# A change to a kernel

A Trainium2 kernel in raw Bass. Each change is traced through the code before it is run; then its result is given, and at the end why.

## The inputs

From the reference program:

~~~python
kernel_name = 'mk_decoder_preln_d1_seqx_r8_92bb44'
~~~

The reference program's inputs, by name, type and shape:

~~~text
x: float32 [8, 256, 256]
ctx_1024: float32 [8, 64, 128]
mask_BxS2_bf1: bool [8, 64]
L0_attn_weight_qkv: float32 [3072, 256]
L0_attn_weight_proj: float32 [256, 2048]
L0_xattn_Wq: float32 [256, 2048]
L0_xattn_Wk: float32 [128, 1024]
L0_xattn_Wv: float32 [128, 1024]
L0_xattn_Wo: float32 [2048, 256]
L0_ffn_gate_kernel: float32 [256, 8]
L0_ffn_w0_kernel: float32 [8, 256, 512]
L0_ffn_w1_kernel: float32 [8, 256, 512]
L0_ffn_wo_kernel: float32 [8, 512, 256]
~~~

## The kernel

This version passes the check below. Parts that the changes do not touch are left out, as marked.

~~~python
import math
from contextlib import ExitStack
import concourse.bass as bass
from concourse import mybir
F32 = mybir.dt.float32
F32R = mybir.dt.float32r
BF16 = mybir.dt.bfloat16
I32 = mybir.dt.int32
U8 = mybir.dt.uint8
ALU = mybir.AluOpType
ACT = mybir.ActivationFunctionType
AX_X = mybir.AxisListType.X
P = 128
# ... lines 14 to 41 left out
def self_attention(nc, cm, w_qkv, w_proj):
    S, HID, NT, D, HC = cm.S, cm.HID, cm.NT, P, cm.HC
    NH = w_proj.shape[1]
    NKV = (w_qkv.shape[2] // D - NH) // 2
    QPG = NH // NKV
    PAIRS, TP, TT = cm.PAIRS, cm.TP, cm.TT
    SCALE = float(D) ** -0.5
    UNITS = 2 * NH
    GROUPS = UNITS // QPG
# ... lines 51 to 54 left out
    x_all, ident, bank = cm.x_all, cm.ident, cm.bank
# ... lines 56 to 70 left out
    WqkvT = wide.split("WqkvT", [P, HC, (NH + 2 * NKV) * D])
# ... lines 72 to 78 left out
    xnT = high_end.split("xnT", [P, HC, TP])
# ... lines 80 to 86 left out
    part = {n: WqkvT[:, :, at] for n, at in zip(("k", "q0", "v", "q1", "q2", "q3"), qkv)}
    part.update({"p%d" % i: WprojT[:, at, :] for i, at in enumerate(proj)})
# ... lines 89 to 92 left out
    staged = {n: slots[i].rearrange("p (a b) -> p a b", a=part[n].hi.shape[1]) for i, n in enumerate(PIECES)}
# ... lines 94 to 106 left out
    first = [(("xt", 0, 0), "q"), (("xt", 0, 1), "t"), (("k", 0, 0), "o0"), (("q", 0, 0, 0), "o1"),
# ... lines 108 to 120 left out
    def late_fills_at(s):
# ... lines 122 to 128 left out
        if p + 1 < PAIRS and u == 24:
            return [("xt", p + 1, 0), ("xt", p + 1, 1)]
# ... lines 131 to 148 left out
    for s in range(STEPS):
# ... lines 150 to 158 left out
        for name in late_fills_at(s):
            banks.use("o1" if name == ("xt", name[1], 0) else "o0", name)
    def dst_of(name):
        what = name[0]
        if what == "xt":
# ... lines 164 to 174 left out
    with nc.Block() as block:
        @block.sync
        def _(sp):
            sp.dma_start(x_all[:, 0:TT, :], x_v[:, 0:TT, :]).then_inc(x_loaded, 16)
            for n in PIECES:
                sp.dma_start(staged[n], view[n]).then_inc(w_loaded[n], 16)
            sp.dma_start(x_all[:, TT:, :], x_v[:, TT:, :]).then_inc(x_rest_loaded, 16)
            sp.wait_ge(w_lo, len(PIECES))
            cm.load_cross_inputs(sp)
            sp.wait_ge(nobody_made, 2)
            sp.dma_start(cm.slots.rearrange("(n p) r -> p n r", p=P),
                         nobody[:].unsqueeze(1).to_broadcast([P, cm.slots.shape[0] // P, cm.ROW]))\
                .then_inc(cm.cleared, 16)
            sp.dma_start(cm.out[NT * P:, :], nobody[:, 0:HID]).then_inc(cm.cleared, 16)
            last = ("xt", PAIRS - 1, 1)
            sp.wait_ge(full[banks.bank(last)], banks.count(last))
            cm.load_cross_keys(sp)
# ... lines 192 to 223 left out
        def _(act):
# ... lines 225 to 232 left out
            def split_hi(n):
                act.wait_ge(w_loaded[n], 16)
                act.activation(part[n].hi, staged[n], ACT.Copy).then_inc(w_hi, 1)
# ... lines 236 to 267 left out
        def _(dve):
# ... lines 269 to 279 left out
            def split_lo(n):
                dve.wait_ge(w_hi, next(splits) + 1)
                dve.tensor_tensor(part[n].lo, staged[n], part[n].hi.bitcast(F32), ALU.subtract).then_inc(w_lo, 1)
            def stats(p, t):
                dve.bn_stats(ln_stats[:, t, :], x_all[:, p * TT + t, :]).then_inc(stats_done, 1)
# ... lines 285 to 290 left out
            def normalize(p, t):
                dve.wait_ge(rstd_ready, p + 1)
                dve.tensor_scalar(xn[:, t, :], x_all[:, p * TT + t, :], ln_mv[:, t, 0:1], ln_rstd[:, t:t + 1],
# ... lines 294 to 297 left out
            def residual(p, b):
                dve.wait_ge(y_full[b], p + 1)
                xt = x_all[:, p * TT + 2 * b:p * TT + 2 * b + 2, :]
                dve.tensor_tensor(xt, bank[("y0", "y1")[b]][:].rearrange("p (t k) -> p t k", t=2), xt, ALU.add)\
# ... lines 302 to 354 left out
        def _(pe):
# ... lines 356 to 367 left out
            def fill(name):
# ... lines 369 to 371 left out
                if what == "xt":
# ... lines 373 to 375 left out
                elif what == "v":
                    t = name[2]
                    for c in range(HC):
                        ins = mm3(pe, bank[n][:], xnT[:, c, t * P:(t + 1) * P], WqkvT[:, c, V_AT:Q_AT],
                                  c == 0, c == HC - 1)
                else:
                    col = K_AT + name[2] * D if what == "k" else Q_AT + (QPG * name[2] + name[3]) * D
                    for c in range(HC):
                        ins = mm3(pe, bank[n][:], WqkvT[:, c, col:col + D], xnT[:, c, :], c == 0, c == HC - 1)
# ... lines 385 to 443 left out
            for s in range(STEPS):
# ... lines 445 to 452 left out
                if name:
                    if name[:1] == ("k",) and name[2] == 0:
                        copied(("xt", name[1], 0))
                        copied(("xt", name[1], 1))
# ... lines 457 to 463 left out
                for name in late_fills_at(s):
                    if name[0] == "xt":
                        pe.wait_ge(xn_ready, (name[1] + 1) * TT)
                    fill(name)
class Order:
    def __init__(self):
        self.at, self.last, self.counts = {}, {}, {}
    def use(self, bank, name, who):
        full, half, free = self.counts.get(bank, (0, 0, 0))
        self.counts[bank] = (full + 1, half + (who == "both"), free + (who != ""))
        self.at[name] = (bank, who, self.counts[bank], self.last.get(bank))
# ... lines 475 to 493 left out
def cross_and_experts(nc, cm, mask, Wq, Wk, Wv, Wo, gate, w0, w1, we):
    HID, NT, HC, PAIRS, TP, TT, S = cm.HID, cm.NT, cm.HC, cm.PAIRS, cm.TP, cm.TT, cm.S
    D = P
    S2 = mask.shape[1]
    NH = Wq.shape[1]
    NG = Wk.shape[1] // D
# ... lines 500 to 503 left out
    NM = NH // 4 * HC
    x_all, ident, bank, slots, out = cm.x_all, cm.ident, cm.bank, cm.slots, cm.out
# ... lines 506 to 508 left out
    ROW = cm.ROW
# ... lines 510 to 517 left out
    GROUPS = [(p * TT, TT) for p in range(PAIRS - 1)] + [(NT - TT, TT // 2), (NT - TT // 2, TT // 2)]
    GL = len(GROUPS) - 1
    group_of = {first + i: g for g, (first, n) in enumerate(GROUPS) for i in range(n)}
# ... lines 521 to 526 left out
    VWs = w_room.split("VWs", [P, NG, 2 * HID])
    M = w_room.split("M", [P, HC, 2, NH, S2])
    VW = w_room.split("VW", [P, NG, 2, HID])
    wo_room = room(cm.WO_AT + 4096, cm.PT_HI_AT)
    wv = wo_room.tile("wv", [P, NG * D])
    kT = wo_room.tile("kT", [P, NG, KP])
    vT = wo_room.tile("vT", [P, NG, KP])
    xnT = wo_room.split("xnT", [P, HC, TP])
# ... lines 535 to 538 left out
    early = room(cm.PROB_AT, cm.END)
    keep = early.tile("keep", [P, PAIRS * KP])
    share = early.tile("share", [P, P])
# ... lines 542 to 558 left out
    gate_w = small.tile("gate", [P, HC, E])
# ... lines 560 to 572 left out
    pos_i = small.tile("pos_i", [P, len(GROUPS), 2, TT], I32)
# ... lines 574 to 582 left out
    packed = [(zone_z, None), (zone_x, None), (zone_z, zone_y),
              (zone_x[:, 0:2, :], zone_x[:, 2:4, :]), (zone_n[:, 0:2, :], zone_n[:, 2:4, :])]
    rowsT_at = [cm.X_AT, cm.X_AT + pair_bytes, cm.XN_AT, cm.XN_AT, cm.PROB_AT + 64]
    rowsT = [room(at, cm.END).tile("rowsT%d" % g, [P, HC, n * P])
             for g, (at, (_, n)) in enumerate(zip(rowsT_at, GROUPS))]
# ... lines 588 to 590 left out
    before = late.tile("before", [P, E, E])
# ... lines 592 to 597 left out
    table = room(cm.X_AT + 2 * pair_bytes, cm.X_AT + 3 * pair_bytes)
    begun = table.tile("begun", [P, TILES, E])
    passed = table.tile("passed", [P, TILES, E])
    place = table.tile("place", [P, TILES, E])
    late = room(bias_at, bias_at + 2048)
    expert_of = late.tile("expert_of", [P, TILES], I32)
    row_of = late.tile("row_of", [P, TILES], I32)
    expert_f = late.tile("expert_f", [P, TILES])
    row_f = late.tile("row_f", [P, TILES])
    W_all = room(cm.W_AT, cm.WO_AT).tile("W", [P, 2 * E, 2, HC * MLP], F32R)
    W = Split(W_all[:, :, 0, :], W_all[:, :, 1, :])
    We = room(cm.WO_AT, cm.PT_HI_AT).tile("We", [P, E, MC, HID])
    rows = room(cm.Z_AT, cm.SMALL_AT).tile("rows", [P, ROWBUFS, ROW])
    loop = room(cm.PT_HI_AT, cm.XN_AT)
    xT = loop.split("xT", [P, 2, HC, P])
    y = loop.tile("y", [P, 2, HID])
    interT = room(cm.PROB_AT + 4096, cm.END).tile("interT", [P, 2, MC, P])
    loop = room(cm.X_AT, cm.IDENT_AT)
    sil = loop.tile("sil", [P, 2, MLP])
    inter = loop.tile("inter", [P, 2, MLP])
    full = {n: sem("full_" + n) for n in bank}
    half = {n: sem("half_" + n) for n in bank if n != "y0"}
    free = {n: sem("free_" + n) for n in bank if n != "y0"}
    wo_loaded, wv_loaded, gate_loaded = sem("wo_loaded"), sem("wv_loaded"), sem("gate_loaded")
    consts = sem("consts")
    mask_ready, share_ready = sem("mask_ready"), sem("share_ready")
    ctx_masked = sem("ctx_masked")
    stats_done, var_ready, rstd_ready, xn_ready = sem("stats_done"), sem("var_ready"), sem("rstd_ready"), sem("xn_ready")
    max_ready, shifted, exp_done = sem("max_ready"), sem("shifted"), sem("exp_done")
    sum_ready, rinv_ready, prob_ready = sem("sum_ready"), sem("rinv_ready"), sem("prob_ready")
    VW_moved = [sem("VW_moved0"), sem("VW_moved1")]
    y_done = full["y0"]
    y_added = sem("y_added")
    g_stats_done, g_var_ready, g_rstd_ready = sem("g_stats_done"), sem("g_var_ready"), sem("g_rstd_ready")
    g_shift_ready, rows_packed, rows_again = sem("g_shift_ready"), sem("rows_packed"), sem("rows_again")
    x_stored, ids_ready = sem("x_stored"), sem("ids_ready")
    routed, taken_ready, gap_ready, gap_exp = sem("routed"), sem("taken_ready"), sem("gap_ready"), sem("gap_exp")
    first_weight, second_weight, pos_ready = sem("first_weight"), sem("second_weight"), sem("pos_ready")
    sofar_ready = sem("sofar_ready")
    scattered = [sem("scattered%d" % g) for g in range(len(GROUPS))]
    late_consts, table_ready = sem("late_consts"), sem("table_ready")
    w_loaded = [sem("w_loaded%d" % e) for e in range(E)]
    we_loaded, w_hi, w_lo = sem("we_loaded"), sem("w_hi"), sem("w_lo")
    rows_loaded = [sem("rows_loaded%d" % i) for i in range(ROWBUFS)]
    xt_full, xt_hi, xt_lo = sem("xt_full"), sem("xt_hi"), sem("xt_lo")
    h0_full, h1_full, silu_done, inter_done = sem("h0_full"), sem("h1_full"), sem("silu_done"), sem("inter_done")
    it_full, it_copied, y_full, y_copied = sem("it_full"), sem("it_copied"), sem("y_full"), sem("y_copied")
# ... lines 645 to 665 stand in the diff
            fills = [("rank", GL - 1, 0)] if part == 0 else \
                [("rt", GL, 0), ("gate", GL, 0), ("rank", GL, 0), ("count", GL, 0)]
        return fills
# ... lines 669 to 683 stand in the diff
        q = p * TT + t - by
        return divmod(q, TT) if 0 <= q < PAIRS * TT else None
    SLOTS = [(p, t) for p in range(PAIRS) for t in range(TT)] + [(PAIRS, 0), (PAIRS, 1)]
    ROT = {0: ("s0", "s1", "y1"), 1: ("q", "t", "y1")}
    READER = {"k": "act", "v": "act", "rt": "act", "gate": "act", "rank": "dve", "count": "dve"}
    order = Order()
    def use_fill(name, banks, i):
        n = "y1" if name[0] in ("gate", "rank") else banks[i % len(banks)]
        order.use(n, name, READER.get(name[0], "both"))
    for i, name in enumerate(start):
        use_fill(name, ("q", "t", "s0", "s1", "o0", "o1", "y1"), i)
    for p, t in SLOTS:
        if p < PAIRS:
            for j in range(2):
                order.use((("q", "t"), ("s0", "s1"))[t % 2][j], ("s", p, t, j), "")
        if earlier_tile(p, t, 2):
            order.use("y0", ("y",) + tuple(earlier_tile(p, t, 2)), "")
        for i, name in enumerate(fills_at(p, t, 0) + fills_at(p, t, 1)):
            use_fill(name, ROT[t % 2], i)
        if earlier_tile(p, t, 1):
            for j in range(2):
                order.use(("o0", "o1")[j], ("t",) + tuple(earlier_tile(p, t, 1)) + (j,), "both")
    def dst_of(name):
        what, i = name[0], name[2]
        b = bank[order.bank(name)][:]
        if what == "xt":
            return xnT[:, i, :], b
        if what in ("k", "v"):
            return {"k": kT, "v": vT}[what][:, 4 * i:4 * i + 4, :], b.rearrange("p (g k) -> p g k", g=4)
        if what == "m":
            h, c = 4 * (i // HC), i % HC
            return (M[:, c, :, h:h + 4, :].view("p b h s -> p h b s"),
                    b.rearrange("p (h b s) -> p h b s", h=4, b=2))
        if what == "vw":
            return VWs[:, i, :], b
        if what == "t":
            return (pT[:, i % 2, 4 * name[3]:4 * name[3] + 4, :], b.rearrange("p (j q) -> p j q", j=4))
        g = name[1]
        n = GROUPS[g][1]
        if what == "rt":
            if n < TT:
                return rowsT[g][:].rearrange("p c n -> p (c n)"), b
            return rowsT[g][:, i, :], b
        if what == "gate":
            return logits[:, 0:n, :], b[:, 0:n * E].rearrange("p (t e) -> p t e", e=E)
    def count(q, j, c=0):
        return j + c if q is None else q * UNROLL + (j + c)
# ... lines 731 to 733 left out
    def wait_added(eng, q, j, c):
        if q is not None:
            eng.wait_ge(row_added, q * 16 * UNROLL + 16 * (j + c))
        elif j + c > 0:
# ... lines 738 to 741 left out
        with eng.Fori(0, (TILES - PEEL - UNROLL) // UNROLL) as q:
            for j in range(PEEL, PEEL + UNROLL):
                run(q, j)
        for j in range(TILES - UNROLL, TILES):
            run(None, j)
    with nc.Block() as block:
        @block.sync
        def _(sp):
            sp.dma_start(wv[:], Wv).then_inc(wv_loaded, 16)
            sp.dma_start(wo[:], Wo.rearrange("(h p) n -> p h n", p=P)).then_inc(wo_loaded, 16)
            sp.dma_start(gate_w[:], gate.rearrange("(c p) e -> p c e", p=P)).then_inc(gate_loaded, 16)
            def move(p, b):
                for src, dst in ((VWs.hi, VW.hi), (VWs.lo, VW.lo)):
                    for h in range(2):
                        sp.dma_start(dst[h * S2:(h + 1) * S2, :, b, :].bitcast(F32),
                                     src[b * S2:(b + 1) * S2, :, h * HID:(h + 1) * HID].bitcast(F32))\
                            .then_inc(VW_moved[b], 16)
            def load_w(e):
                for half_of, w in enumerate((w0, w1)):
                    sp.dma_start(W.lo[:, 2 * e + half_of, :].bitcast(F32).rearrange("p (c n) -> p c n", c=HC),
                                  w[e].rearrange("(c p) n -> p c n", p=P)).then_inc(w_loaded[e], 16)
            def load_we(e):
                sp.dma_start(We[:, e, :, :], we[e].rearrange("(c p) n -> p c n", p=P)).then_inc(we_loaded, 16)
            for p in range(PAIRS):
                for g in range(NG):
                    at = ("vw", p, g)
                    sp.wait_ge(free[order.bank(at)], order.free(at))
                for b in range(2):
                    if p > 0:
                        sp.wait_ge(y_done, TT * (p - 1) + 2 * b + 2)
                    move(p, b)
                    if (p, b) == (PAIRS - 1, 0):
                        for i in range(NM):
                            at = ("m", p, i)
                            sp.wait_ge(free[order.bank(at)], order.free(at))
                        for e in (0, 1):
                            load_w(e)
            for e in range(4):
                load_we(e)
            for moved in VW_moved:
                sp.wait_ge(moved, 64 * PAIRS)
            for e in (2, 3):
                load_w(e)
            sp.wait_ge(shifted, 2 * NT)
            for e in (4, 5):
                load_w(e)
                load_we(e)
            sp.wait_ge(y_done, NT)
# ... lines 790 to 796 stand in the diff
            def load_rows(q, j):
                wait_added(sp, q, j, 1 - ROWBUFS)
                at = sp.value_load(row_of[0:1, bass.ds(count(q, j), 1)], min_val=0, max_val=EMPTY)
                sp.dma_start(rows[:, j % ROWBUFS, :], slots[bass.ds(at, P), :]).then_inc(rows_loaded[j % ROWBUFS], 16)
            all_tiles(sp, load_rows)
            sp.wait_ge(row_added, 16 * TILES)
        @block.gpsimd
        def _(pool):
            pool.memset(minus_half[:], -0.5).then_inc(consts, 1)
            pool.memset(share[:], 1.0 / P).then_inc(consts, 1)
            pool.wait_ge(consts, 2)
            def power(p):
                pool.wait_ge(var_ready, p + 1)
                pool.tensor_tensor(ln_rstd[:], ln_var[:], minus_half[:], ALU.pow).then_inc(rstd_ready, 1)
            def group_power(g):
                n = GROUPS[g][1]
                if g > 0:
# ... lines 814 to 819 stand in the diff
                    pool.wait_ge(cm.cleared, 32)
                if g == 1:
                    pool.wait_ge(full[order.bank(("gate", 0, 0))], order.full(("gate", 0, 0)))
                if g == 2:
                    pool.wait_ge(scattered[0], 16 * 2 * TT)
                    pool.wait_ge(full[order.bank(("gate", 1, 0))], order.full(("gate", 1, 0)))
                if g == GL - 1:
                    pool.wait_ge(scattered[1], 16 * 2 * TT)
                if g == GL:
                    for last in (("t", PAIRS - 1, TT - 2, 1), ("gate", GL - 1, 0)):
                        pool.wait_ge(full[order.bank(last)], order.full(last))
                for rows_of in packed[g]:
                    if rows_of is not None:
# ... lines 833 to 839 stand in the diff
                    pool.wait_ge(ids_ready, ids_by[g])
                    pool.wait_ge(first_weight, g + 1)
                    pool.wait_ge(rows_packed, first + n)
                else:
                    pool.wait_ge(second_weight, g + 1)
# ... lines 845 to 851 stand in the diff
            pool.memset(ones[:], 1.0).then_inc(consts, 1)
            for e in range(E):
                pool.memset(experts[:, :, e:e + 1], float(e)).then_inc(consts, 1)
            pool.wait_ge(consts, E + 3)
            pool.affine_select(earlier[:], ones[:], pattern=[[1, P]], base=-1, channel_multiplier=-1,
                               compare_op=ALU.is_ge, fill=0.0).then_inc(consts, 1)
            ids(0)
            for p, t in SLOTS:
                q = p * TT + t
                if (p, t) == (2, 0):
                    ids(1)
                if (p, t) == (3, 0):
                    ids(2)
                if (p, t) == (3, 1):
                    group_power(2)
                    pool.iota(before[:], pattern=[[1, E], [-1, E]], base=0, channel_multiplier=0,
                              allow_small_or_imprecise_dtypes=True).then_inc(late_consts, 1)
                    pool.iota(numbers[:], pattern=[[1, TILES]], base=0, channel_multiplier=0,
                              allow_small_or_imprecise_dtypes=True).then_inc(late_consts, 1)
                    pool.iota(steps_of[:], pattern=[[0, E], [P, NT]], base=0, channel_multiplier=0,
                              allow_small_or_imprecise_dtypes=True).then_inc(late_consts, 1)
                    pool.wait_ge(late_consts, 3)
                    pool.memset(steps_of[:, :, 0:1], -1.0).then_inc(late_consts, 1)
                elif packs_at(p, t) is not None:
                    if packs_at(p, t) == GL - 1:
                        ids(GL - 1)
                    group_power(packs_at(p, t))
                if p < PAIRS:
                    pool.wait_ge(rinv_ready, q + 1)
# ... lines 881 to 899 stand in the diff
                wait_added(pool, None, j, 0)
                pool.indirect_dma_start(out[:, :],
                                        bass.IndirectOffsetOnAxis(rows[:, j % ROWBUFS, ID:ID + 1].bitcast(I32), 0),
                                        y[:, j % 2, :], None, compute_op=ALU.add).then_inc(row_added, 16)
        @block.scalar
        def _(act):
            def high(name):
                n, who = order.bank(name), order.who(name)
                if who == "dve":
                    return
                dst, src = dst_of(name)
                if name[0] == "vw" and name[1] > 0 and name[2] == 0:
                    for moved in VW_moved:
                        act.wait_ge(moved, 64 * name[1])
                if name[0] == "rt" and name[1] < 2 and name[2] == 0:
                    act.wait_ge(x_stored, 16 * (name[1] + 1))
                if name[0] == "gate" and name[1] > 0:
                    act.wait_ge(taken_ready, name[1])
# ... lines 918 to 933 stand in the diff
                    act.wait_ge(scattered[0], 16 * 2 * TT)
                if g == 3:
                    act.wait_ge(scattered[1], 16 * 2 * TT)
                act.wait_ge(g_shift_ready, g + 1)
                for rows_of, done in zip(packed[g], (rows_packed, rows_again)):
                    if rows_of is not None:
                        for i in range(n):
                            act.activation(rows_of[:, i, 0:HID], x_all[:, first + i, :], ACT.Identity,
                                           scale=g_rstd[:, i:i + 1], bias=g_shift[:, i:i + 1]).then_inc(done, 1)
            def pack_again(g):
                first, n = GROUPS[g]
                for i in range(n):
                    act.wait_ge(rows_packed, first + i + 1)
                    act.activation(packed[g][1][:, i, 0:HID], packed[g][0][:, i, 0:HID], ACT.Copy).then_inc(rows_again, 1)
            def exp_gap(g):
                n = GROUPS[g][1]
                act.wait_ge(gap_ready, g + 1)
                act.activation(gap[:, 0:n], gap[:, 0:n], ACT.Exp).then_inc(gap_exp, 1)
            def split_hi(*of):
                for i in of:
                    act.wait_ge(w_loaded[i // 2], 32)
                    act.activation(W.hi[:, i, :], W.lo[:, i, :].bitcast(F32), ACT.Copy).then_inc(w_hi, 1)
            def tile_highs(p, t):
                if earlier_tile(p, t, 1):
                    for j in range(2):
                        high(("t",) + tuple(earlier_tile(p, t, 1)) + (j,))
            act.wait_ge(consts, 2)
            act.activation(share_r[:], share[:], ACT.Copy).then_inc(share_ready, 1)
            for name in start:
                high(name)
            for p, t in SLOTS:
                if p < PAIRS:
                    act.wait_ge(shifted, 2 * (p * TT + t + 1))
                    act.activation(prob[:, t % 2, :], prob[:, t % 2, :], ACT.Exp, scale=SCALE).then_inc(exp_done, 1)
                if places_at(p, t) is not None:
# ... lines 969 to 975 stand in the diff
                if t < 3:
                    tile_highs(p, t)
                for name in fills_at(p, t, 1):
                    high(name)
                if t == 3:
                    tile_highs(p, t)
                if packs_at(p, t) is not None:
                    pack(packs_at(p, t))
                if (p, t) == (PAIRS, 0):
                    split_hi(0, 1)
            exp_gap(GL)
            split_hi(2, 3, 4, 5)
            def run(q, j):
                if j == 0 and q is None:
                    copy_hi(None, 0)
                act.wait_ge(h0_full, count(q, j, 1))
                act.activation(sil[:, j % 2, :], bank[H0_BANKS[j % 2]][:], ACT.Silu).then_inc(silu_done, 1)
                if q is not None or j > 0:
                    copy_it(q, j - 1)
                if q is not None or j < LAST:
                    copy_hi(q, j + 1)
                if q is None and 2 * j + 6 < 2 * E:
                    split_hi(2 * j + 6, 2 * j + 7)
            def copy_it(q, j):
                act.wait_ge(it_full, count(q, j, 1))
                act.activation(interT[:, j % 2, :, :].rearrange("p c n -> p (c n)"), bank[IT_BANK][:], ACT.Copy)\
                    .then_inc(it_copied, 1)
            def copy_hi(q, j):
                act.wait_ge(xt_full, count(q, j, 1))
                act.activation(xT.hi[:, j % 2, :, :].rearrange("p c n -> p (c n)"), bank[XT_BANK][:, 0:HC * P],
                               ACT.Copy).then_inc(xt_hi, 1)
            all_tiles(act, run)
            copy_it(None, LAST)
        @block.vector
        def _(dve):
            step = Steps()
            def low(name):
                n = order.bank(name)
                if order.who(name) == "both":
                    dst, src = dst_of(name)
                    if name[0] == "vw" and name[1] > 0 and name[2] == 0:
                        for moved in VW_moved:
                            dve.wait_ge(moved, 64 * name[1])
                    dve.wait_ge(half[n], order.half(name))
                    dve.tensor_tensor(dst.lo, src, dst.hi.bitcast(F32), ALU.subtract).then_inc(free[n], 1)
            def split_lo(*of):
                for i in of:
# ... lines 1023 to 1025 left out
            def tile(p, t):
                return x_all[:, p * TT + t, :]
# ... lines 1028 to 1068 left out
            def residual(p, t):
                n = order.bank(("y", p, t))
                dve.wait_ge(full[n], order.full(("y", p, t)))
                dve.tensor_tensor(tile(p, t), bank[n][:, 0:HID], tile(p, t), ALU.add).then_inc(y_added, 1)
            def group_stats(p, t):
                q = p * TT + t
                g = group_of[q]
                first, n = GROUPS[g]
                dve.wait_ge(y_added, q + 1)
# ... lines 1078 to 1084 left out
            def group_shift(g):
                n = GROUPS[g][1]
# ... lines 1087 to 1089 left out
            def pack(g):
                first, n = GROUPS[g]
                dve.wait_ge(g_rstd_ready, g + 1)
                for i in range(n):
                    dve.tensor_scalar(packed[g][0][:, i, 0:HID], x_all[:, first + i, :], g_mv[:, i, 0:1],
                                      g_rstd[:, i:i + 1], ALU.subtract, ALU.mult).then_inc(rows_packed, 1)
            def pick_two(g):
                first, n = GROUPS[g]
# ... lines 1098 to 1100 left out
                at = ("gate", g, 0)
# ... lines 1102 to 1124 left out
            def place_rows(g):
                first, n = GROUPS[g]
                hot, slot = onehot[:, :, 0:n, :], work[:, 0:n, :]
                b = bank[order.bank(("rank", g, 0))]
                placed = free[order.bank(("rank", g, 0))]
                dve.wait_ge(gap_exp, g + 1)
                dve.tensor_scalar(gap_plus[:, 0:n], gap[:, 0:n], 1.0, None, ALU.add).then_inc(routed, step.one())
                dve.wait_ge(full[order.bank(("rank", g, 0))], order.full(("rank", g, 0)))
                dve.scalar_tensor_tensor(slot, experts[:, 0:n, :], float(REGION),
                                         b[:, 0:n * E].rearrange("p (t e) -> p t e", e=E),
                                         ALU.mult, ALU.add).then_inc(placed, 1)
                dve.wait_ge(routed, step.n)
                dve.reciprocal(packed[g][0][:, :, WEIGHT], gap_plus[:, 0:n]).then_inc(first_weight, 1)
                dve.wait_ge(placed, order.free(("rank", g, 0)))
                dve.tensor_tensor(hot, slot.unsqueeze(1).to_broadcast([P, 2, n, E]), hot, ALU.mult)\
                    .then_inc(routed, step.one())
                dve.wait_ge(first_weight, g + 1)
                if packed[g][1] is not None:
                    dve.tensor_tensor(packed[g][1][:, :, WEIGHT], gap[:, 0:n], packed[g][0][:, :, WEIGHT], ALU.mult)\
                        .then_inc(second_weight, 1)
                else:
                    dve.tensor_tensor(second[:, 0:n], gap[:, 0:n], packed[g][0][:, :, WEIGHT], ALU.mult)\
                        .then_inc(routed, step.one())
                dve.wait_ge(routed, step.n)
                dve.tensor_reduce(pos[:, :, 0:n], hot, AX_X, ALU.add).then_inc(routed, step.one())
                dve.wait_ge(routed, step.n)
                dve.tensor_copy(pos_i[:, g, :, 0:n], pos[:, :, 0:n]).then_inc(pos_ready, 1)
                if g < GL:
                    dve.tensor_reduce(sums[:], taken[:, first:first + n, :].rearrange("p t e -> p e t"), AX_X, ALU.add)\
                        .then_inc(routed, step.one())
                    dve.wait_ge(routed, step.n)
                    if g == 0:
                        dve.tensor_copy(sofar[:], sums[:]).then_inc(sofar_ready, 1)
                    else:
                        dve.wait_ge(sofar_ready, g)
                        dve.tensor_tensor(sofar[:], sofar[:], sums[:], ALU.add).then_inc(sofar_ready, 1)
            def weigh_again(g):
                dve.wait_ge(scattered[g], 16 * TT)
                dve.tensor_copy(packed[g][0][:, :, WEIGHT], second[:]).then_inc(second_weight, 1)
            def tile_table():
                at = ("count", GL, 0)
                n = order.bank(at)
                dve.wait_ge(late_consts, 4)
                dve.wait_ge(x_stored, 16 * (GL - 1))
# ... lines 1169 to 1181 left out
                dve.scalar_tensor_tensor(base[:], experts[:, 0, :], float(REGION // P), start_of[:], ALU.mult, ALU.subtract)\
                    .then_inc(routed, step.one())
                by_tile = numbers[:].unsqueeze(2).to_broadcast([P, TILES, E])
                dve.tensor_tensor(begun[:], start_of[:].unsqueeze(1).to_broadcast([P, TILES, E]), by_tile, ALU.is_le)\
                    .then_inc(routed, step.one())
                dve.wait_ge(routed, step.n)
                dve.tensor_tensor(passed[:], end_of[:].unsqueeze(1).to_broadcast([P, TILES, E]), by_tile, ALU.is_le)\
                    .then_inc(routed, step.one())
                dve.tensor_tensor(place[:], base[:].unsqueeze(1).to_broadcast([P, TILES, E]), by_tile, ALU.add)\
                    .then_inc(routed, step.one())
                dve.wait_ge(routed, step.n)
                dve.tensor_reduce(expert_f[:], passed[:], AX_X, ALU.add).then_inc(routed, step.one())
                dve.tensor_tensor(begun[:], begun[:], passed[:], ALU.subtract).then_inc(routed, step.one())
                dve.wait_ge(routed, step.n)
                dve.tensor_scalar(expert_of[:], expert_f[:], float(E - 1), None, ALU.min).then_inc(table_ready, 1)
                dve.scalar_tensor_tensor(place[:], place[:], float(-EMPTY // P), begun[:], ALU.add, ALU.mult)\
                    .then_inc(routed, step.one())
                dve.wait_ge(routed, step.n)
                dve.tensor_reduce(row_f[:], place[:], AX_X, ALU.add).then_inc(routed, step.one())
                dve.wait_ge(routed, step.n)
                dve.tensor_scalar(row_of[:], row_f[:], float(P), float(EMPTY), ALU.mult, ALU.add).then_inc(table_ready, 1)
            def tile_lows(p, t):
                if earlier_tile(p, t, 1):
                    for j in range(2):
                        low(("t",) + tuple(earlier_tile(p, t, 1)) + (j,))
            dve.wait_ge(cm.cross_loaded, 16 * 4)
            dve.tensor_copy(keep[:], keep_u8[:]).then_inc(mask_ready, 1)
            dve.wait_ge(mask_ready, 1)
            dve.tensor_tensor(ctxT[:], ctxT[:], keep[:], ALU.mult).then_inc(ctx_masked, 1)
            layer_norm_stats(0)
            mean_and_variance(0)
            dve.tensor_scalar(bias[:], keep[:], -1.0, -NEG, ALU.add, ALU.mult).then_inc(mask_ready, 1)
            normalize(0)
            for name in start:
                low(name)
            for p, t in SLOTS:
                if p < PAIRS:
                    softmax_shift(p, t)
                if earlier_tile(p, t, 2):
                    residual(*earlier_tile(p, t, 2))
                    group_stats(*earlier_tile(p, t, 2))
                if p < PAIRS:
                    if t < 3:
                        softmax_sum(p, t)
                    for name in fills_at(p, t, 0):
                        low(name)
                    if t == 3:
# ... lines 1229 to 1234 stand in the diff
                    for name in fills_at(p, t, 1):
                        low(name)
                if t == 3:
                    tile_lows(p, t)
                if p + 1 < PAIRS:
                    if t == 0:
                        layer_norm_stats(p + 1)
# ... lines 1242 to 1248 stand in the diff
                if picks_at(p, t) is not None:
                    pick_two(picks_at(p, t))
            pack(GL)
            place_rows(GL - 1)
            pick_two(GL)
            place_rows(GL)
            tile_table()
            dve.wait_ge(table_ready, 2)
            split_lo(0, 1, 2, 3, 4, 5)
            def copy_lo(q, j):
                dve.wait_ge(xt_hi, count(q, j, 1))
                dve.tensor_tensor(xT.lo[:, j % 2, :, :].rearrange("p c n -> p (c n)"), bank[XT_BANK][:, 0:HC * P],
                                  xT.hi[:, j % 2, :, :].rearrange("p c n -> p (c n)").bitcast(F32),
                                  ALU.subtract).then_inc(xt_lo, 1)
            def copy_y(q, j):
                dve.wait_ge(y_full, count(q, j, 1))
                wait_added(dve, q, j, -1)
                dve.tensor_scalar(y[:, j % 2, :], bank[Y_BANK][:, 0:HID], rows[:, j % ROWBUFS, WEIGHT:WEIGHT + 1],
                                  None, ALU.mult).then_inc(y_copied, 1)
            def run(q, j):
                if j == 0 and q is None:
                    copy_lo(None, 0)
                if q is not None or j < LAST:
                    copy_lo(q, j + 1)
                dve.wait_ge(h1_full, count(q, j, 1))
                dve.wait_ge(silu_done, count(q, j, 1))
                dve.tensor_tensor(inter[:, j % 2, :], bank[H1_BANKS[j % 2]][:], sil[:, j % 2, :], ALU.mult)\
                    .then_inc(inter_done, 1)
                if q is not None or j > 0:
                    copy_y(q, j - 1)
                if q is None and 2 * j + 6 < 2 * E:
                    split_lo(2 * j + 6, 2 * j + 7)
            all_tiles(dve, run)
            copy_y(None, LAST)
        @block.tensor
        def _(pe):
            def wait_free(name):
                prior = order.before(name)
                if prior is None:
                    return
                if prior[0] == "s":
                    pe.wait_ge(shifted, 2 * (prior[1] * TT + prior[2]) + prior[3] + 1)
                elif prior[0] == "y":
                    pe.wait_ge(y_added, prior[1] * TT + prior[2] + 1)
                else:
                    pe.wait_ge(free[order.bank(prior)], order.free(prior))
            def copied(name):
                pe.wait_ge(free[order.bank(name)], order.free(name))
            def fill(name):
# ... lines 1298 to 1300 left out
                if what == "xt":
# ... lines 1302 to 1305 left out
                elif what in ("k", "v"):
# ... lines 1307 to 1313 left out
                elif what == "m":
# ... lines 1315 to 1317 left out
                    for j in range(4):
                        h, c = 4 * (i // HC) + j, i % HC
                        ins = pe.matmul(bank[n][:, j * P:(j + 1) * P], WqT[:, h, c * P:(c + 1) * P],
                                        kT[:, h // 2, :], start=True, stop=True, skip_group_check=True)
                elif what == "vw":
# ... lines 1323 to 1329 left out
                elif what == "rt":
                    ins = transpose_rows(p, i, bank[n])
                elif what == "gate":
                    ins = gate_logits(p, bank[n])
                elif what == "rank":
# ... lines 1335 to 1338 left out
            def transpose_rows(g, i, b):
                first, n = GROUPS[g]
                pe.wait_ge(rows_packed, first + n)
                for c in ((i,) if n == TT else range(HC)):
                    for t in range(n):
                        at = (c * n + t) * P if n < TT else t * P
                        ins = pe.transpose(b[:, at:at + P], packed[g][0][:, t, c * P:(c + 1) * P], ident[:])
                return ins
            def gate_logits(g, b):
                n = GROUPS[g][1]
                for c in range(HC if n == TT else 1):
                    copied(("rt", g, c))
                if g == 0:
                    pe.wait_ge(gate_loaded, 16)
                for t in range(n):
                    for c in range(HC):
                        ins = pe.matmul(b[:, t * E:(t + 1) * E], rowsT[g][:, c, t * P:(t + 1) * P], gate_w[:, c, :],
                                        start=c == 0, stop=c == HC - 1, skip_group_check=True)
                return ins
            def ranks(g, b):
                first, n = GROUPS[g]
# ... lines 1360 to 1373 left out
            def counts(b):
                first, n = GROUPS[GL]
# ... lines 1376 to 1380 left out
            def scores(p, t):
# ... lines 1382 to 1384 left out
                if t == 0:
                    for c in range(HC):
                        copied(("xt", p, c))
# ... lines 1388 to 1390 left out
                for j in range(2):
                    n = order.bank(("s", p, t, j))
                    wait_free(("s", p, t, j))
                    for c in range(HC):
# ... lines 1395 to 1436 left out
            def xt(q, j):
# ... lines 1438 to 1440 left out
                for c in range(HC):
# ... lines 1442 to 1446 left out
            def hidden(q, j, e, half_of, banks, done):
                for c in range(HC):
                    w = Split(*[a[:, bass.ds(e * 2 + half_of, 1), c * MLP:(c + 1) * MLP]
                                .rearrange("p a n -> p (a n)") for a in (W.hi, W.lo)])
                    ins = mm3(pe, bank[banks[j % 2]][:], xT[:, j % 2, c, :], w, c == 0, c == HC - 1)
# ... lines 1452 to 1467 left out
            xt(None, 0)
            def run(q, j):
# ... lines 1470 to 1478 left out
                if q is not None or j < LAST:
                    xt(q, j + 1)
# ... lines 1481 to 1498 left out
def decoder_layer(nc, x, ctx_in, mask, w_qkv, w_proj, Wq, Wk, Wv, Wo, gate, w0, w1, wo, out):
# ... lines 1500 to 1503 left out
    cm.HC = cm.HID // P
    cm.NT = cm.B * cm.S // P
    cm.PAIRS = cm.B // 2
    cm.TP = 2 * cm.S
    cm.TT = cm.TP // P
    cm.ROW = cm.HID + 2
    E, tokens = w0.shape[0], cm.NT * P
    packed = cm.TT * cm.ROW * 4
# ... lines 1512 to 1515 left out
    cm.SMALL_AT = cm.Z_AT + packed
# ... lines 1517 to 1523 left out
    with ExitStack() as ctx:
# ... lines 1525 to 1527 left out
        cm.x_all = Room(cm, "x", cm.X_AT, cm.IDENT_AT).tile("all", [P, cm.NT, cm.HID])
        cm.ident = Room(cm, "x", cm.IDENT_AT, cm.CTX_AT).tile("ident", [P, P])
        cm.slots = nc.dram_tensor("slots", [E * tokens + P, cm.ROW], F32).ap()
# ... lines 1531 to 1537 left out
        def load_cross_inputs(eng):
            for to, of in ((cm.WqT[:], Wq), (cm.ctxT[:], ctx_in),
                           (cm.keep_u8[:], mask.rearrange("(a b) s -> a (b s)", a=1).to_broadcast([P, cross_width]))):
                eng.dma_start(to, of).then_inc(cm.cross_loaded, 16)
# ... lines 1542 to 1545 left out
        cross_and_experts(nc, cm, mask, Wq, Wk, Wv, Wo, gate, w0, w1, wo)
# ... lines 1547 to 1585 left out
~~~

## The check

Each version is built for the chip and then run in the instruction-level simulator with its race detector on. The run must end, and the outputs must be finite and agree with the reference within bounds. A version can fail by a data race, a semaphore race, a deadlock, NaN or inf, wrong values, a read of memory that it has not written, or a refusal by the build. The simulator fills memory that was never written with NaN and refuses most reads of bytes that still belong to an earlier tile. The race detector takes semaphore waits and drains, with what follows from them, as order. Queue order serves between TensorE's matmuls and transposes, except in the row-tile case below; on another engine it does not order a compute instruction's write after an earlier compute instruction's read, whatever the distance. It also counts as data races, when nothing orders them, two engines on one PSUM bank and 32-partition quadrant, reads included; two matmuls from different row tiles of one tiling mode into one bank and quadrant; and two Pool instructions in which different Q7 cores both read or both write the same 16 partitions, the cores being counted from each operand's start partition. A wait on an engine's compute instruction covers its earlier compute instructions. Most reads of SBUF or PSUM bytes last written under another tensor's name are refused, padding included.

## Change 1, to the kernel above

~~~diff
--- before.py
+++ after.py
@@ -645,21 +645,22 @@
     row_added = sem("row_added")
     H0_BANKS, H1_BANKS, XT_BANK, IT_BANK, Y_BANK = ("q", "t"), ("s0", "s1"), "o0", "o1", "y0"
     start = [("k", 0, 0), ("k", 0, 1), ("v", 0, 0), ("v", 0, 1)] + [("m", 0, i) for i in range(NM)] + \
-            [("xt", 0, c) for c in range(HC)] + [("vw", 0, g) for g in range(NG)]
+            [("xt", 0, c) for c in range(HC)]
     def fills_at(p, t, part):
         fills = []
-        if p + 1 < PAIRS:
+        if p < PAIRS and t < 2:
+            fills = [("vw", p, 4 * t + 2 * part + i) for i in range(2)]
+        elif p + 1 < PAIRS:
             fills = [(name[0], p + 1) + name[1:] for name in {
-                (0, 0): [("k", 0)], (0, 1): [("k", 1)], (1, 0): [("v", 0)], (1, 1): [("v", 1)],
-                (2, 0): [("vw", g) for g in range(3)], (2, 1): [("vw", g) for g in range(3, NG)],
+                (2, 0): [("k", 0), ("k", 1)], (2, 1): [("v", 0), ("v", 1)],
                 (3, 0): [("xt", c) for c in range(HC)] + [("m", i) for i in range(3)],
                 (3, 1): [("m", i) for i in range(3, NM)]}[t, part]]
         if 1 <= p < PAIRS and t == 2:
-            fills = [("rt", p - 1, c) for c in range(HC)] + fills if part == 0 else fills + [("gate", p - 1, 0)]
-        if 2 <= p < PAIRS and (t, part) == (0, 1):
-            fills = fills + [("rank", p - 2, 0)]
-        if (p, t, part) == (PAIRS - 1, 3, 0):
-            fills = fills + [("rank", GL - 2, 0)]
+            early = part == (0 if p == PAIRS - 1 else 1)
+            fills = ([("rt", p - 1, c) for c in range(HC)] if early else []) + fills + \
+                ([("gate", p - 1, 0)] if part == 1 else [])
+        if 1 <= p < PAIRS and (t, part) == (3, 0):
+            fills = [("rank", p - 1, 0)] + fills
         if (p, t) == (PAIRS, 0):
             fills = [("rt", GL - 1, 0)] if part == 0 else [("gate", GL - 1, 0)]
         if (p, t) == (PAIRS, 1):
@@ -669,15 +670,11 @@
     def packs_at(p, t):
         return p - 1 if 1 <= p < PAIRS and t == 1 else GL - 1 if (p, t) == (PAIRS - 1, 3) else None
     def picks_at(p, t):
-        if 1 <= p < PAIRS - 1 and t == 3:
-            return p - 1
-        return {(PAIRS - 1, 2): GL - 2, (PAIRS, 0): GL - 1}.get((p, t))
+        return p - 1 if 1 <= p < PAIRS and t == 2 else GL - 1 if (p, t) == (PAIRS, 0) else None
     def places_at(p, t):
-        if 2 <= p < PAIRS and t == 0:
-            return p - 2
-        return GL - 2 if (p, t) == (PAIRS - 1, 3) else None
+        return p - 1 if 1 <= p < PAIRS and t == 3 else None
     def second_at(p, t):
-        return p - 2 if 2 <= p < PAIRS and t == 1 else None
+        return p - 2 if 2 <= p < PAIRS and t == 0 else None
     def again_by(g):
         return sum(n for (_, n), (_, b) in zip(GROUPS[:g + 1], packed) if b is not None)
     def earlier_tile(p, t, by):
@@ -790,7 +787,7 @@
             for e in (6, 7):
                 load_w(e)
                 load_we(e)
-            sp.wait_ge(x_stored, 16 * len(GROUPS))
+            sp.wait_ge(x_stored, 16 * (GL - 1))
             sp.wait_ge(table_ready, 2)
             for g, (_, n) in enumerate(GROUPS):
                 sp.wait_ge(scattered[g], 16 * 2 * n)
@@ -814,6 +811,13 @@
                     pool.wait_ge(rows_packed, sum(m for _, m in GROUPS[:g]))
                 pool.wait_ge(g_var_ready, g + 1)
                 pool.tensor_tensor(g_rstd[:, 0:n], g_var[:, 0:n], minus_half[:, 0:n], ALU.pow).then_inc(g_rstd_ready, 1)
+            def store_x(g):
+                first, n = GROUPS[g]
+                pool.wait_ge(y_added, first + n)
+                if g > 0:
+                    pool.wait_ge(x_stored, 16 * g)
+                pool.dma_start(out[first * P:(first + n) * P, :].rearrange("(t p) k -> p t k", p=P),
+                              x_all[:, first:first + n, :]).then_inc(x_stored, 16)
             def ids(g):
                 first, n = GROUPS[g]
                 if g == 0:
@@ -833,7 +837,7 @@
                         pool.iota(rows_of[:, :, ID].bitcast(I32), pattern=[[P, n]], base=first * P,
                                   channel_multiplier=1).then_inc(ids_ready, 1)
             ids_by = [sum((a is not None) + (b is not None) for a, b in packed[:g + 1]) for g in range(len(GROUPS))]
-            def scatter(g, k):
+            def scatter(g, k, of=None):
                 first, n = GROUPS[g]
                 if k == 0:
                     pool.wait_ge(pos_ready, g + 1)
@@ -845,7 +849,7 @@
                     if packed[g][1] is not None:
                         pool.wait_ge(rows_again, again_by(g))
                 rows_of = packed[g][k] if packed[g][k] is not None else packed[g][0]
-                for t in range(n):
+                for t in of or range(n):
                     pool.indirect_dma_start(slots[:, :], bass.IndirectOffsetOnAxis(pos_i[:, g, k, t:t + 1], 0),
                                             rows_of[:, t, :], None).then_inc(scattered[g], 16)
             power(0)
@@ -881,19 +885,22 @@
                     pr = prob[:, t % 2, :].rearrange("p (h s) -> p h s", s=S2)
                     pool.tensor_tensor(pr, pr, rinv[:, t % 2, :].unsqueeze(2).to_broadcast([P, NH, S2]), ALU.mult)\
                         .then_inc(prob_ready, 1)
+                if packs_at(p, t) is not None:
+                    store_x(packs_at(p, t))
                 if t == 1 and p + 1 < PAIRS:
                     power(p + 1)
                 if places_at(p, t) is not None:
                     scatter(places_at(p, t), 0)
-                    if packed[places_at(p, t)][1] is not None:
-                        scatter(places_at(p, t), 1)
                 if second_at(p, t) is not None:
                     scatter(second_at(p, t), 1)
+            scatter(GL - 2, 1, range(0, 2))
             ids(GL)
             group_power(GL)
+            scatter(GL - 2, 1, range(2, TT))
             for g in (GL - 1, GL):
                 for k in range(2):
                     scatter(g, k)
+            store_x(GL)
             pool.wait_ge(x_stored, 16 * len(GROUPS))
             for j in range(TILES):
                 pool.wait_ge(y_copied, j + 1)
@@ -918,16 +925,8 @@
                 act.wait_ge(full[n], order.full(name))
                 act.activation(dst.hi if who == "both" else dst, src, ACT.Copy)\
                     .then_inc(half[n] if who == "both" else free[n], 1)
-            def store_x(g):
-                first, n = GROUPS[g]
-                act.wait_ge(y_added, first + n)
-                if g > 0:
-                    act.wait_ge(x_stored, 16 * g)
-                act.dma_start(out[first * P:(first + n) * P, :].rearrange("(t p) k -> p t k", p=P),
-                              x_all[:, first:first + n, :]).then_inc(x_stored, 16)
             def pack(g):
                 first, n = GROUPS[g]
-                store_x(g)
                 if g == 0:
                     act.wait_ge(cm.cleared, 32)
                 if g == 2:
@@ -969,7 +968,6 @@
                     exp_gap(places_at(p, t))
                 if (p, t) == (PAIRS, 1):
                     exp_gap(GL - 1)
-                    store_x(GL)
                     pack_again(GL)
                 for name in fills_at(p, t, 0):
                     high(name)
@@ -1229,6 +1227,8 @@
                         softmax_sum(p, t)
                 if packs_at(p, t) is not None:
                     group_shift(packs_at(p, t))
+                if (p, t) == (PAIRS - 1, 3):
+                    place_rows(places_at(p, t))
                 if t < 3:
                     tile_lows(p, t)
                 if p < PAIRS:
@@ -1242,7 +1242,7 @@
                     if t == 1:
                         mean_and_variance(p + 1)
                         normalize(p + 1)
-                if places_at(p, t) is not None:
+                if places_at(p, t) is not None and p < PAIRS - 1:
                     place_rows(places_at(p, t))
                 if second_at(p, t) is not None:
                     weigh_again(second_at(p, t))
~~~

### Trace

1. Hunks in order.
 - `start`/`fills_at`: `vw` leaves the prologue and goes to slots t=0,1 of its own pair. `k` and `v` of p+1 go to t=2. `rt`/`gate` stay at t=2. `rank` for group p-1 goes to the front of the (t=3, part 0) fills. PSUM banks are reassigned through `use_fill`.
 - `picks_at`, `places_at`, `second_at`: pick at t=2, place at t=3, second weight at t=0 of the next pair.
 - sync: the `x_stored` wait falls to 16*(GL-1).
 - Pool: `store_x` is added, `scatter` gains `of`, and calls are reordered.
 - Scalar: `store_x` is removed, with its `y_added` and `x_stored` waits.
 - Vector: `place_rows` runs early at (PAIRS-1, 3) and otherwise at slot end, only for p < PAIRS-1.

2. Sizes. `packed` has five entries and GROUPS has PAIRS-1+2, so PAIRS=4 and GL=4. The zones split 0:2 and 2:4, so TT=4 and NT=16. The residual view of a 512-column bank with t=2 gives HID=256 and HC=2. `k` has two fills of four groups, so NG=8. `kT[:, h // 2]` gives NH=16, hence NM = 16//4*2 = 8. The new `vw` indices `4 * t + 2 * part + i` run 0,1 / 2,3 / 4,5 / 6,7, each group once.

3. Does the late `vw` meet its consumers in time? sync waits `free` for all eight `vw` of pair p, then calls `move(p, b)`. They are filled in (p,0) and (p,1). The first y of pair p is in slot (p,2), since `earlier_tile(p, t, 2)` maps (p,2) to (p,0). `move(p, 1)` waits `y_done` >= 4(p-1)+4, whose y is in slot (p,1). VWs is rewritten only after `act.wait_ge(moved, 64 * name[1])`, and DVE waits the same. No cycle appears here.

4. May `v` of p+1 overwrite `vT` under `vw` of p? The ScalarE copy of `v` waits `full`, posted by a PE instruction issued after the `vw` matmuls of slots (p,0) and (p,1). A wait on a compute instruction covers its engine's earlier compute instructions, so the read is ordered. `load_we(0..3)` and `load_w(0)`, `load_w(1)` still follow the `free` waits on `vw` and `m` of the last pair.

5. Slot (1,2), fills in order: part 0 k0, k1; part 1 rt0, rt1, v0, v1, gate. ROT[0] gives k0 s0, k1 s1, rt0 y1, rt1 s0, v0 s1, v1 y1, gate y1. All but gate's later reader are copied by ScalarE in that order, and `gate` waits `copied(("rt", g, c))`, which precede it. ScalarE's rt0 waits `x_stored` >= 16. Pool's `store_x(0)` in slot (1,1) waits `y_added` >= 4, given by DVE's residual of (0,3) in slot (1,1). It advances.

6. Slot (1,3), by hand. `fills_at(1, 3, 0)`: `p + 1 < PAIRS` gives xt0, xt1, m0, m1, m2 for pair 2. Then `fills = [("rank", p - 1, 0)] + fills` puts rank 0 first. Part 1 is m3..m7. `use_fill` numbers the concatenation: i=0 rank, forced to y1; i=1 xt0, ROT[1][1]="t"; i=2 xt1, ROT[1][2]="y1"; i=3 m0 "q"; i=4 m1 "t"; i=5 m2 "y1". So xt1 is the next user of y1 after rank 0.

7. Who frees y1 after rank? READER says "dve", so `order.use` counts one `free` and no `half`. The increment is in `place_rows`: `dve.scalar_tensor_tensor(slot, ...).then_inc(placed, 1)`. `wait_free` on xt1 has the prior rank 0, which is neither "s" nor "y", so it goes to `pe.wait_ge(free[order.bank(prior)], order.free(prior))`. The call inside `fill` stands in left-out lines. If it were absent, xt1 would write y1 without waiting for DVE's read; `wait_free` is defined for exactly this use.

8. Is `place_rows(0)` ahead of what needs xt1 on DVE? In slot (1,3) DVE runs `for name in fills_at(p, t, 0): low(name)`. `low(rank)` skips, because its reader is not "both". `low(("xt", 2, 0))` goes through on bank t. `low(("xt", 2, 1))` runs `dve.wait_ge(half[n], order.half(name))` on y1. `half` there comes from ScalarE's `high`, which waits `full[n]` from PE's xt1, which waits `free` from `place_rows(0)`. The early call is `if (p, t) == (PAIRS - 1, 3)`, false for (1,3). The other is `if places_at(p, t) is not None and p < PAIRS - 1`, after both loops of `low`. DVE is in order, so it never reaches that call.

9. Could an earlier y1 `free` or `half` satisfy these waits? The counts in `Order.use` are cumulative per bank, and each name waits for its own count. The missing increment is rank's own, so PE's threshold cannot be met by prior ones. ScalarE is not the escape: `exp_gap(0)` runs before the fills and its `gap_ready` comes from `pick_two(0)` in (1,2), but `high(xt1)` still stops on `full`.

10. The last pair: `fills_at(3, 3, 0)` is only rank 2, and the early `place_rows` precedes everything else on y1. The earlier arrangement put ranks 0 and 1 at the end of (t=0, part 1), with no split fill behind them on y1 in that slot. Only slots (1,3) and (2,3) carry the cycle, and (1,3) is met first.

11. Remaining places. The moved `store_x` waits `y_added` before reading x and waits its previous `x_stored`. The sync wait of 16*3 is backed by `scattered` waits, and Pool itself waits 16*5 before any `row_added` DMA to `out`. `scatter(GL - 2, 1, range(0, 2))` and `range(2, TT)` together issue four DMAs, so `scattered[2]` totals 128.

12. Weighing: the cycle PE xt1 → DVE `place_rows(0)` → DVE `low(xt1)` → ScalarE `high(xt1)` → PE xt1 depends on no timing. Nothing traced earlier than slot (1,3) fails. The forecast is that the run stops there with the engines waiting on one another.

Verdict before the run: it deadlocks (chance of passing: 4 in 100).

### Result

The version deadlocked.

~~~text
DeadlockException: Deadlock detected!
simulate(): machine quiescent with 38 timeline(s) still parked — deadlock:
  core 0 I-6724: parked on SemWait { wait: SyncWait { sync_type: semaphore, id: 166, ant_name: Some("b_free_s0"), wait_mode: sem_ge_imm, wait_value: Some(11), wait_reg: None }, receive_overhead_ns: 0 }
  core 0 I-7108: parked on SemWait { wait: SyncWait { sync_type: semaphore, id: 186, ant_name: Some("b_rinv_ready"), wait_mode: sem_ge_imm, wait_value: Some(8), wait_reg: None }, receive_overhead_ns: 35 }
  core 0 I-7650: parked on SemWait { wait: SyncWait { sync_type: semaphore, id: 156, ant_name: Some("b_full_y1"), wait_mode: sem_ge_imm, wait_value: Some(15), wait_reg: None }, receive_overhead_ns: 8 }
[cut]
~~~

## Trying a fix

Steps 6 to 8 found it. b_full_y1 at 15 is ScalarE's wait for xt1 of pair 2, and b_rinv_ready at 8 is Pool in slot (1,3). The repair must free rank's bank before DVE's part 0 lows; the last pair's call position comes after them.

~~~diff
--- before.py
+++ after.py
@@ -1222,4 +1222,6 @@
                     if t < 3:
                         softmax_sum(p, t)
+                    if places_at(p, t) is not None and p < PAIRS - 1:
+                        place_rows(places_at(p, t))
                     for name in fills_at(p, t, 0):
                         low(name)
@@ -1243,6 +1245,4 @@
                         mean_and_variance(p + 1)
                         normalize(p + 1)
-                if places_at(p, t) is not None and p < PAIRS - 1:
-                    place_rows(places_at(p, t))
                 if second_at(p, t) is not None:
                     weigh_again(second_at(p, t))
~~~

In slots (1,3) and (2,3) place_rows now frees y1 before DVE waits for xt1. Its own waits rest on exp_gap, which ScalarE reaches before its fills, and on rank, PE's first fill there. Both need only pick_two and softmax_shift, already passed. The last pair keeps its place. The risks are a left-out wait inside ranks and a race over reused room that the stop at slot (1,3) hid. Chance of passing: 77 in 100.

The patched version passed the check.

The run confirms that the cycle is gone; the patched version was not run on a chip. The patch cures it for slots (1,3) and (2,3), but DVE now waits for rank before the part 0 lows and `softmax_sum`. "Both need only pick_two and softmax_shift" leaves out that rank on `y1` also needs ScalarE's copy of gate, if left-out `fill` calls `wait_free`. ScalarE makes that copy in the slot before, ahead of `exp_gap`, so it closes no cycle. "The repair must free rank's bank before DVE's part 0 lows" is too strict: before `low` of xt1 is early enough. `use_fill` could instead give rank `s0`, outside `ROT[1]`; untried.

## Why change 1 failed

The deciding rule is the code's: each engine meets its waits in program order. Before the change, ranks 0 and 1 were the last fills of (t=0, part 1) in pairs 2 and 3, so `place_rows` at that slot's end had no later fill of the slot behind it. A chip would hang too (not run); the Trainium skill's page on debugging hangs names unsatisfiable semaphore waits as a cause.

The trace in hindsight. Steps 6 to 8 decided it. The phrase "All but gate's later reader are copied by ScalarE" in step 5 is unclear, and false if it leaves gate out: READER gives gate "act", so ScalarE copies gate too. The step's conclusion stands. Step 7 rested on the left-out call of `wait_free` in `fill`; the stop at xt1 and the pass of the patched version support it without printing PE's wait. The pass shows that the moved `vw`, `store_x` and split `scatter` of steps 3, 4 and 11 pass the simulator together; no run tested one of them alone.

To carry over. When a fill whose bank is freed by a late routine is moved ahead of others, number the rotation and check that the routine does not depend on any later fill on that bank, whether through a consumer that its own engine runs first or through a wait on another engine.
